# A change to a kernel

A Trainium2 kernel in raw Bass. Each change is traced through the code before it is run; then its result is given, and at the end why.

## The inputs

From the reference program:

~~~python
kernel_name = 'mk_seq_postln_d1_jaxref_r8_20844c'
_drawn_inputs = setup_inputs
def setup_inputs(seed: int=0):
    np.random.seed(seed)
    _w = jnp.asarray
    def _L0_attn_setup():
        import jax, jax.numpy as jnp
        import numpy as np
        HEADS = 16
        SEGS = 8
        def _rotate_half(x):
            x1, x2 = jnp.split(x, 2, axis=-1)
            return jnp.concatenate([-x2, x1], axis=-1)
        def _split_heads(t, h):
            b, n, dim = t.shape
            d = dim // h
            return t.reshape(b, n, h, d).transpose(0, 2, 1, 3).reshape(b * h, n, d)
        def _merge_heads(t, b, h):
            c, n, d = t.shape
            return t.reshape(b, h, n, d).transpose(0, 2, 1, 3).reshape(b, n, h * d)
        key = jax.random.key(seed)
        ks = jax.random.split(key, 5)
        b, n, dim = (2, 512, 128)
        x = jax.random.normal(ks[0], (b, n, dim), dtype=jnp.float32)
        w = lambda k: jax.random.normal(k, (dim, dim), dtype=jnp.float32) * 0.02
        return {'x': x, 'Wq': w(ks[1]), 'Wkv': w(ks[2]), 'Wo': w(ks[3]), 'bo': jnp.zeros((dim,), jnp.float32), 'Wo0': w(ks[4]), 'bo0': jnp.zeros((dim,), jnp.float32)}
    _L0_attn_in = _L0_attn_setup()
    def _L0_ffn_setup():
        import jax, jax.numpy as jnp
        import numpy as np
        B, S, H, F, E = (4, 256, 128, 512, 8)
        key = jax.random.key(seed)
        ks = jax.random.split(key, 8)
        s = 1.0 / np.sqrt(H)
        sf = 1.0 / np.sqrt(F)
        return {'x': jax.random.normal(ks[0], (B, S, H), jnp.float32), 'wr': jax.random.uniform(ks[1], (H, E), jnp.float32, -s, s), 'br': jax.random.uniform(ks[2], (E,), jnp.float32, -s, s), 'w1': jax.random.uniform(ks[3], (E, H, F), jnp.float32, -s, s), 'b1': jax.random.uniform(ks[4], (E, F), jnp.float32, -s, s), 'w2': jax.random.uniform(ks[5], (E, F, H), jnp.float32, -sf, sf), 'b2': jax.random.uniform(ks[6], (E, H), jnp.float32, -sf, sf)}
    _L0_ffn_in = _L0_ffn_setup()
    _d = {'L0_attn_x': _L0_attn_in['x'], 'L0_attn_Wq': _L0_attn_in['Wq'], 'L0_attn_Wkv': _L0_attn_in['Wkv'], 'L0_attn_Wo': _L0_attn_in['Wo'], 'L0_attn_bo': _L0_attn_in['bo'], 'L0_attn_Wo0': _L0_attn_in['Wo0'], 'L0_attn_bo0': _L0_attn_in['bo0'], 'L0_ffn_wr': _L0_ffn_in['wr'], 'L0_ffn_br': _L0_ffn_in['br'], 'L0_ffn_w1': _L0_ffn_in['w1'], 'L0_ffn_b1': _L0_ffn_in['b1'], 'L0_ffn_w2': _L0_ffn_in['w2'], 'L0_ffn_b2': _L0_ffn_in['b2']}
    _x0 = _d['L0_attn_x']
    _d['L0_attn_x'] = jax.random.normal(jax.random.fold_in(jax.random.key(seed), 1), (32, 256, 128), dtype=_x0.dtype)
    del _x0
    return _d
def setup_inputs(seed=0):
    import zlib
    import numpy as np
    out = dict(_drawn_inputs(seed))
    spreads = {'L0_attn_bo': (0.0, 0.1), 'L0_attn_bo0': (0.0, 0.1)}
    factors = {'L0_attn_Wq': 8.0,
     'L0_attn_Wkv': 2.697,
     'L0_attn_Wo': 2.929,
     'L0_attn_Wo0': 5.347,
     'L0_ffn_b1': 3.136}
    for name, (base, spread) in spreads.items():
        noise = np.random.default_rng([zlib.crc32(name.encode()), seed]).standard_normal(out[name].shape)
        drawn = base * np.exp(spread * noise) if base else spread * noise
        out[name] = jnp.asarray(drawn.astype(out[name].dtype))
    for name, factor in factors.items():
        out[name] = (out[name] * factor).astype(out[name].dtype)
    return out
~~~

## The kernel

This version passes the check below. Parts that the changes do not touch are left out, as marked.

~~~python
from contextlib import ExitStack
import numpy as np
import concourse.bass as bass
from concourse import mybir
F32 = mybir.dt.float32
BF16 = mybir.dt.bfloat16
I32 = mybir.dt.int32
ACT = mybir.ActivationFunctionType
ALU = mybir.AluOpType
AX = mybir.AxisListType
P = 128
BATCHES, SEQ, DIM = 32, 256, 128
HEADS, HD = 16, 8
SEG = 32
WIN = 2 * SEG
UNITS = BATCHES * SEQ // P
TOKENS = BATCHES * SEQ
EXPERTS, FF = 8, 512
CH = FF // P
ROW = DIM + 4
# ... lines 21 to 23 left out
MASKED = -1e30
EPS = 1e-5
SCALE = float(HD) ** -0.5
CF = {}
CB = {}
def _layout(table, widths):
    at = 0
    for name, w in widths:
# ... lines 32 to 38 stand in the diff
    f = np.zeros((P, NF), np.float32)
    b = np.zeros((P, NB), np.float32)
    def put(a, table, name, v):
        lo, hi = table[name]
        a[:, lo:hi] = np.broadcast_to(v, (P, hi - lo))
    p = np.arange(P)
    put(f, CF, "ident", np.eye(P))
    inv_freq = (np.float32(1.0) / np.float32(10000.0) ** (np.arange(0, HD, 2, dtype=np.float32) / np.float32(HD)))
    angle = np.arange(SEQ, dtype=np.float32)[:, None] * inv_freq.astype(np.float32)[None, :]
# ... lines 48 to 61 stand in the diff
    put(f, CF, "first", REGION * np.arange(8)[None])
    put(f, CF, "part", p[:, None])
    put(f, CF, "half", -0.5)
    put(f, CF, "upto", 128.0 * np.arange(64)[None])
    e = np.arange(8)
# ... lines 67 to 84 stand in the diff
    return f, b.astype(mybir.dt.np(BF16))
def layer(nc, x, wq, wkv, wo, bo, wo0, bo0, wr, br, w1, b1, w2, b2, cf, cb, out):
    ctx = ExitStack()
    with ctx:
        def sb(name, shape, dt=F32):
            return ctx.enter_context(nc.sbuf_tensor(name, shape, dt))
        def psum(name, shape):
            return ctx.enter_context(nc.psum_tensor(name, shape, F32))
        def sem(name):
            return ctx.enter_context(nc.semaphore(name))
        routed = nc.dram_tensor("routed_rows", [EXPERTS * REGION + P, ROW], F32).ap()
        x_rows = x.rearrange("b (c p) d -> b p c d", p=P)
# ... lines 97 to 103 stand in the diff
        w2_sb = sb("w2_sb", [P, EXPERTS * CH * P])
        bias_in = sb("bias_in", [EXPERTS, FF + P])
        bias_rest = sb("bias_rest", [EXPERTS, 2, FF + P])
        bias_part = sb("bias_part", [EXPERTS, 3, FF + P], BF16)
        bias3 = sb("bias3", [3, EXPERTS, FF + P], BF16)
        def cfs(name, rows=P):
            lo, hi = CF[name]
            return cf_sb[0:rows, lo:hi]
        def cbs(name, rows=P):
            lo, hi = CB[name]
            return cb_sb[0:rows, lo:hi]
        ident, ident_b = cfs("ident"), cbs("ident")
        mask = cbs("mask").rearrange("p (c n) -> p c n", c=2)
        pick = cbs("pick", 96).rearrange("p (c n) -> p c n", c=2)
        x_in = sb("x_in", [P, 2, 2, P])
        x_bias = sb("x_bias", [P, 4, P])
        xT = sb("xT", [P, 2, SEQ])
# ... lines 121 to 129 stand in the diff
        max_part = sb("max_part", [96, 2, P], BF16)
        prob = sb("prob", [P, 2, 1024])
        prob_t = sb("prob_t", [P, 2, 1024])
        tree = sb("tree", [P, 32, 16])
        tree2 = sb("tree2", [P, 32, 8])
        tree3 = sb("tree3", [P, 32, 4])
# ... lines 136 to 143 stand in the diff
        mean_part = sb("mean_part", [P, 2, 1])
        row = sb("row", [P, 4, ROW])
        x1T = sb("x1T", [P, 2, P])
# ... lines 147 to 169 left out
        S = psum("S", [P, 4, 512])
        O = psum("O", [P, 2, 512])
        B6 = psum("B6", [P, 512])
        B7 = psum("B7", [P, 512])
        weights_in, experts_in, biases_in, bias_parts_in = sem("weights_in"), sem("experts_in"), sem("biases_in"), sem("bias_parts_in")
# ... lines 175 to 184 stand in the diff
        shifted, prob_ready, prob_t_ready = sem("shifted"), sem("prob_ready"), sem("prob_t_ready")
        tree_step, key_sum_ready, total_made, inverse_ready, inverse_wide, inverse_copied = (
            sem(n) for n in ("tree_step", "key_sum_ready", "total_made", "inverse_ready", "inverse_wide", "inverse_copied"))
        values_made, headed_ready = sem("values_made"), sem("headed_ready")
        attn_made, resid_ready, stats_ready, mv_ready, veps_ready, inv_ready, rstd_ready = (
            sem(n) for n in ("attn_made", "resid_ready", "stats_ready", "mv_ready", "veps_ready", "inv_ready", "rstd_ready"))
        row_ready, x1T_made, x1T_ready, route_made = sem("row_ready"), sem("x1T_made"), sem("x1T_ready"), sem("route_made")
        score_ready, top_ready, at_top_ready, keyed_ready, ktop_ready, chosen_ready = (
            sem(n) for n in ("score_ready", "top_ready", "at_top_ready", "keyed_ready", "ktop_ready", "chosen_ready"))
        rank_made, place8_ready, place_prod_ready, place_ready, place_i_ready, base_ready = (
            sem(n) for n in ("rank_made", "place8_ready", "place_prod_ready", "place_ready", "place_i_ready", "base_ready"))
# ... lines 196 to 201 left out
        sum2_ready, stats2_ready, mv2_ready, veps2_ready, rstd2_ready, done_ready, token_ready = (
            sem(n) for n in ("sum2_ready", "stats2_ready", "mv2_ready", "veps2_ready", "rstd2_ready", "done_ready", "token_ready"))
        tile_out = [sem(f"tile_out{i}") for i in range(RING)]
        WEIGHTS = 16 * 11
        def held(eng, count):
            return count if isinstance(count, int) else eng.compute_val(count)
# ... lines 208 to 219 stand in the diff
        def tile_loop(eng, slot):
            for t in range(2 * RING):
                slot(t, t // RING, t, t, t % RING)
            with eng.Fori(2, TILES // RING - 1) as r:
# ... lines 224 to 231 left out
        def _(sp):
# ... lines 233 to 242 left out
            sp.dma_start(bo_sb[:, 1], bo.partition_broadcast(P)).then_inc(weights_in, 16)
            sp.dma_start(bo_sb[SEG:P, 0], bo.partition_broadcast(P - SEG)).then_inc(weights_in, 16)
            sp.dma_start(bo_sb[0:SEG, 0], bo0.partition_broadcast(SEG)).then_inc(weights_in, 16)
            sp.dma_start(bias_in[:, 0:FF], b1).then_inc(biases_in, 16)
            sp.dma_start(bias_in[:, FF:], b2).then_inc(biases_in, 16)
# ... lines 248 to 254 stand in the diff
            def load(batch, par):
                sp.wait_ge(x_bias_ready, batch - 1)
# ... lines 257 to 266 stand in the diff
            sp.wait_ge(pads_out, 16 * (EXPERTS + 1))
            def slot(t, r, lo, hi, j):
                if lo >= RING:
                    sp.wait_ge(sum2_ready, t - (RING - 1))
                    sp.wait_ge(token_ready, t - (RING - 1))
                at = sp.value_load(tile_row_i[0:1, bass.ds(t, 1)], min_val=0, max_val=EXPERTS * REGION)
                sp.dma_start(rows_in[:, j], routed[bass.ds(at, P), :]).then_inc(rows_loaded[j], 16)
            tile_loop(sp, slot)
            for i in range(RING):
                sp.wait_ge(tile_out[i], 16 * (TILES // RING))
        @block.tensor
        def _(pe):
            def turn_x(batch, par):
                pe.wait_ge(x_loaded[par], (batch // 2 + 1) * 16 if isinstance(batch, int) else batch * 8 + (8 if par else 16))
# ... lines 281 to 290 stand in the diff
                    mm = pe.transpose(B6[:, pair * P:(pair + 1) * P],
# ... lines 292 to 317 stand in the diff
                c, par = j % 2, j // 2
                nv, nx, nq = b + j // 2 + 1, b + j // 2 + 2, b + (j + 3) // 2
                prep_v = j % 2 == 0 and hi // 2 + 1 < BATCHES
                prep_x = j % 2 == 0 and hi // 2 + 2 < BATCHES
# ... lines 322 to 364 stand in the diff
                    pe.wait_ge(prob_ready, k + 1)
# ... lines 366 to 372 stand in the diff
                if lo >= 4 and j % 2 == 0:
                    rank(b + j // 2 - 2)
                totals(k)
# ... lines 376 to 382 stand in the diff
                for i in range(2):
                    mm = pe.matmul(B7[:, P + 8 * i:P + 8 * i + 8], x1T[:, i], wr_sb[:, :], start=True, stop=True)
                mm.then_inc(route_made, 1)
# ... lines 386 to 394 left out
            def values(k, b, lo, j):
# ... lines 396 to 399 left out
                if lo >= 1:
                    pe.wait_ge(headed_ready, k)
                if j % 2 == 0:
                    pe.wait_ge(v_ready, batches)
# ... lines 404 to 425 stand in the diff
                both = chosen[:, :, :].rearrange("p a e -> p (a e)")
                pe.matmul(B7[:, 0:16], cbs("below"), both, start=True, stop=False, skip_group_check=True)
                pe.matmul(B7[:, 8:16], cbs("ones"), chosen[:, 0], start=False, stop=True, skip_group_check=True)
# ... lines 429 to 465 stand in the diff
            def turn_rows(t, r, tlo, j):
                pe.wait_ge(rows_loaded[j], r * 16 + 16)
# ... lines 468 to 510 left out
            tile_loop(pe, tile_slot)
# ... lines 512 to 541 stand in the diff
                                  AX.X, ALU.max).then_inc(max_ready, 1)
            def max_parts(k, c, m, j):
                dst = max_part[:, c].rearrange("m (s b i) -> m s b i", s=2, b=2)
                def by_segment(a):
                    return a[:, :].rearrange("m (s i) -> m s i", s=2)
# ... lines 547 to 553 stand in the diff
                dve.wait_ge(neg_ready, k + 1)
                dve.tensor_copy(dst[0:32], wide(neg_max)).then_inc(part1_ready, 1)
                if m is not None:
# ... lines 557 to 565 left out
            def invert(u):
                dve.wait_ge(total_made, u + 1)
                dve.reciprocal(inverse[:, :], B7[0:32, P:P + WIN]).then_inc(inverse_ready, 1)
# ... lines 569 to 577 stand in the diff
                return a[:, :].unsqueeze(2).to_broadcast([P, 2, 8])
# ... lines 579 to 588 left out
            def key_experts(m):
                dve.wait_ge(at_top_ready, m + 1)
                dve.tensor_tensor(keyed[:, :, :], at_top[:, :, :], both(cfs("rev")), ALU.mult).then_inc(keyed_ready, 1)
# ... lines 592 to 601 left out
            def deviation_parts(u, c):
                dve.wait_ge(resid_ready, u + 1)
                dve.bn_stats(stats[:, :], resid[:, c]).then_inc(stats_ready, 1)
            def deviation(u, c):
                settled(dve)
                dve.wait_ge(stats_ready, u + 1)
                dve.bn_aggr(mean_var[:, c], stats[:, :]).then_inc(mv_ready, 1)
# ... lines 609 to 631 left out
            def slot(k, b, lo, hi, j):
# ... lines 633 to 636 left out
                prep_x = j % 2 == 0 and hi // 2 + 2 < BATCHES
                prep_q = j % 2 == 1 and (hi + 3) // 2 < BATCHES
                m = b + j // 2 - 2 if lo >= 4 and j % 2 == 0 else None
                placed = b + j // 2 - 2 if lo >= 5 and j % 2 else None
                if placed is not None:
                    positions.sent = 16 * (placed // 2) if isinstance(k, int) else b * 8 - 16
# ... lines 643 to 682 stand in the diff
                for step in (add_score, top_score, find_top, key_experts, top_key, one_hot):
# ... lines 684 to 756 left out
        def _(act):
            def copy_xT(batch, par):
                act.wait_ge(xT_made, batch + 1)
# ... lines 760 to 775 stand in the diff
                               scale=SCALE).then_inc(prob_ready, 1)
            def copy_x1T(m, read):
# ... lines 778 to 784 stand in the diff
                    act.wait_ge(row_out[ring], sent)
# ... lines 786 to 792 stand in the diff
                prep_v = j % 2 == 0 and hi // 2 + 1 < BATCHES
                prep_x = j % 2 == 0 and hi // 2 + 2 < BATCHES
                prep_q = j % 2 == 1 and (hi + 3) // 2 < BATCHES
                if lo >= 4 and j % 2 == 0:
# ... lines 797 to 819 stand in the diff
            copy_x1T(UNITS // 2 - 2, None)
            normalise(UNITS - 1, 1, 3, 16 * ((UNITS - 1) // 4))
            copy_x1T(UNITS // 2 - 1, None)
# ... lines 823 to 838 left out
        def _(pool):
# ... lines 840 to 845 left out
            for i in range(4):
                nc.gpsimd.tensor_copy(row[:, i, DIM:DIM + 1], cfs("tok")[:, i:i + 1]).then_inc(token_set, 1)
# ... lines 848 to 858 stand in the diff
            def add_bias(batch, par, blo):
                pool.wait_ge(x_loaded[par], (batch // 2 + 1) * 16 if isinstance(batch, int) else batch * 8 + (8 if par else 16))
                if blo >= 2:
                    pool.wait_ge(resid_ready, add_bias.used)
                nc.gpsimd.tensor_tensor(x_bias[:, 2 * par:2 * par + 2], x_in[:, par], bo_sb[:, :, :], ALU.add).then_inc(x_bias_ready, 1)
            def sum_keys(u, c):
                src = prob[:, c].rearrange("p (g k) -> p g k", k=SEG)
                steps = [src, tree[:, :, :], tree2[:, :, :], tree3[:, :, :], tree4[:, :, :]]
                pool.wait_ge(prob_ready, u + 1)
                for n in range(4):
                    w = SEG >> (n + 1)
                    nc.gpsimd.tensor_tensor(steps[n + 1], steps[n][:, :, 0:w], steps[n][:, :, w:2 * w], ALU.add).then_inc(tree_step, 1)
                    pool.wait_ge(tree_step, u * 4 + n + 1)
                nc.gpsimd.tensor_tensor(key_sum[:, :].unsqueeze(2), tree4[:, :, 0:1], tree4[:, :, 1:2], ALU.add).then_inc(key_sum_ready, 1)
            def inverse_deviation(u, c):
                units = held(pool, u + 1)
                settled(pool)
                pool.wait_ge(mv_ready, units)
                nc.gpsimd.tensor_scalar(mean_neg[:, c], mean_var[:, c, 0:1], -1.0, 0.0, ALU.mult, ALU.add)
                nc.gpsimd.tensor_scalar(veps[:, :], mean_var[:, c, 1:2], 1.0, EPS, ALU.mult, ALU.add).then_inc(veps_ready, 1)
                pool.wait_ge(veps_ready, units)
                nc.gpsimd.tensor_tensor(rstd[:, c], veps[:, :], cfs("half"), ALU.pow).then_inc(inv_ready, 1)
                pool.wait_ge(inv_ready, units)
                nc.gpsimd.tensor_tensor(mean_part[:, c], mean_neg[:, c], rstd[:, c], ALU.mult).then_inc(rstd_ready, 1)
            def send(u, m, ring, ulo):
# ... lines 884 to 894 left out
                nc.gpsimd.indirect_dma_start(out=routed, out_offset=bass.IndirectOffsetOnAxis(ap=place_i[:, ring:ring + 1], axis=0),
                                             in_=row[:, ring], in_offset=None).then_inc(row_out[ring], 16)
            def slot(k, b, lo, hi, j):
                c = j % 2
                nv, nx, nq = b + j // 2 + 1, b + j // 2 + 2, b + (j + 3) // 2
# ... lines 900 to 928 stand in the diff
            for e in range(EXPERTS):
# ... lines 930 to 937 left out
                nc.gpsimd.tensor_tensor(rstd2[:, j % 2], veps2[:, :], cfs("half"), ALU.pow).then_inc(rstd2_ready, 1)
# ... lines 939 to 971 left out
~~~

## The check

Each version is built for the chip and then run in the instruction-level simulator with its race detector on. The run must end, and the outputs must be finite and agree with the reference within bounds. A version can fail by a data race, a semaphore race, a deadlock, NaN or inf, wrong values, a read of memory that it has not written, or a refusal by the build. The simulator fills memory that was never written with NaN and refuses most reads of bytes that still belong to an earlier tile.

## Change 1, to the kernel above

~~~diff
--- before.py
+++ after.py
@@ -32,7 +32,7 @@
         table[name] = (at, at + w)
         at += w
     return at
-NF = _layout(CF, [("ident", P), ("cos", SEQ), ("sin", SEQ), ("own8", 8), ("pairs", WIN), ("heads", 2 * P), ("tok", 4),
+NF = _layout(CF, [("ident", P), ("cos", SEQ), ("sin", SEQ), ("own2", 2), ("pairs", WIN), ("heads", 2 * P), ("tok", 4),
                   ("rev", 8), ("first", 8), ("part", 1), ("half", 1), ("upto", 64), ("before", 64), ("tile", TILES)])
 NB = _layout(CB, [("ident", P), ("mask", 2 * 512), ("pick", 2 * 512), ("below", P), ("ones", P)])
 def constants():
@@ -48,14 +48,14 @@
     angle = np.concatenate([angle, angle], axis=-1).astype(np.float32)
     d = p % HD
     put(f, CF, "cos", np.cos(angle)[:, d].T)
-    put(f, CF, "sin", (np.sin(angle)[:, d] * np.where(d < HD // 2, -1.0, 1.0)[None, :]).T)
-    put(f, CF, "own8", (p[:, None] // HD % 8 == np.arange(8)[None]))
+    put(f, CF, "sin", (np.sin(angle)[:, d] * np.where(d < HD // 2, 1.0, -1.0)[None, :]).T)
+    put(f, CF, "own2", (p[:, None] // HD % 2 == np.arange(2)[None]))
     c = np.arange(WIN)
     put(f, CF, "pairs", (p[:, None] // 64 == c[None] // 32) & (p[:, None] % 32 == c[None] % 32))
     heads = np.zeros((P, 2, P), np.float32)
     for n in range(32):
-        half, pair, h = n // 16, n // 8 % 2, n % 8
-        heads[n, pair, (half * 8 + h) * HD:(half * 8 + h + 1) * HD] = 1.0
+        pair, h = n // HEADS, n % HEADS
+        heads[n, pair, h * HD:(h + 1) * HD] = 1.0
     put(f, CF, "heads", heads.reshape(P, -1))
     put(f, CF, "tok", p[:, None] + P * np.arange(4)[None])
     put(f, CF, "rev", 8.0 - np.arange(8)[None])
@@ -67,18 +67,17 @@
     put(f, CF, "before", (e[None, :] <= e[:, None]).reshape(1, 64))
     put(f, CF, "tile", np.arange(TILES)[None])
     put(b, CB, "ident", np.eye(P))
-    mask = np.zeros((P, 2, 2, 8, SEG), np.float32)
+    mask = np.zeros((P, 2, HEADS, SEG), np.float32)
     block, query = p // SEG % 2, p % SEG
     key = np.arange(SEG)
     causal = (block[:, None] == 1) & (key[None, :] > query[:, None])
-    mask += np.where(causal, MASKED, 0.0)[:, None, None, None, :]
-    mask[:SEG, 0, 0] = MASKED
+    mask += np.where(causal, MASKED, 0.0)[:, None, None, :]
+    mask[:SEG, 0] = MASKED
     put(b, CB, "mask", mask.reshape(P, -1))
-    pick = np.zeros((4, 32, 2, 2, 8, SEG), np.float32)
-    for half in range(2):
-        for pair in range(2):
-            for h in range(8):
-                pick[:3, half * 16 + pair * 8 + h, half, pair, h] = 1.0
+    pick = np.zeros((4, 32, 2, HEADS, SEG), np.float32)
+    for pair in range(2):
+        for h in range(HEADS):
+            pick[:3, pair * HEADS + h, pair, h] = 1.0
     put(b, CB, "pick", pick.reshape(P, -1))
     put(b, CB, "below", p[:, None] < p[None, :])
     put(b, CB, "ones", 1.0)
@@ -97,7 +96,7 @@
         out_rows = out.rearrange("b n d -> (b n) d")
         cf_sb, cb_sb = sb("cf_sb", [P, NF]), sb("cb_sb", [P, NB], BF16)
         wq_sb, wkv_sb, wo_sb, wo0_sb = (sb(n, [P, P]) for n in ("wq_sb", "wkv_sb", "wo_sb", "wo0_sb"))
-        wq_rot, wkv_rot = sb("wq_rot", [P, P]), sb("wkv_rot", [P, P])
+        wo_own, wo0_own = sb("wo_own", [P, 2, P]), sb("wo0_own", [P, 2, P])
         wr_sb, br_sb = sb("wr_sb", [P, 8]), sb("br_sb", [P, 8])
         bo_sb = sb("bo_sb", [P, 2, P])
         w1_sb = sb("w1_sb", [P, EXPERTS * FF])
@@ -121,9 +120,9 @@
         k_cos, k_sin, q_cos, q_sin = (sb(n, [P, SEQ]) for n in ("k_cos", "k_sin", "q_cos", "q_sin"))
         qT = sb("qT", [P, 2, SEQ])
         kv_win = sb("kv_win", [P, 2, 8, 2, SEG])
-        k_own = sb("k_own", [P, 2, 8, SEQ])
-        V_STEP = 4 * P + HD
-        v_own = sb("v_own", [P, 2, 4 * V_STEP])
+        k_own = sb("k_own", [P, 2, HEADS, SEQ])
+        V_STEP = 4 * P + 2 * HD
+        v_own = sb("v_own", [P, 2, 2 * V_STEP])
         row_max = sb("row_max", [P, 2, 32])
         neg_max, rest1 = sb("neg_max", [32, 64]), sb("rest1", [32, 64])
         part2 = sb("part2", [32, 64], BF16)
@@ -136,8 +135,8 @@
         tree4 = sb("tree4", [P, 32, 2])
         key_sum = sb("key_sum", [P, 32])
         inverse = sb("inverse", [32, 64])
-        inverse_sb = sb("inverse_sb", [P, P])
-        headed = sb("headed", [P, 2, P])
+        inverse_sb = sb("inverse_sb", [P, 2, P])
+        headed = sb("headed", [P, 2, 2, P])
         resid = sb("resid", [P, 2, P])
         stats, mean_var, veps, rstd = sb("stats", [P, 6]), sb("mean_var", [P, 2, 2]), sb("veps", [P, 1]), sb("rstd", [P, 2, 1])
         mean_neg = sb("mean_neg", [P, 2, 1])
@@ -175,10 +174,11 @@
         x_loaded = [sem(f"x_loaded{i}") for i in range(2)]
         setup_dve, setup_pool = sem("setup_dve"), sem("setup_pool")
         xT_made, xT_ready = sem("xT_made"), sem("xT_ready")
-        k_made, k_turned, k_ready, k_own_ready = sem("k_made"), sem("k_turned"), sem("k_ready"), sem("k_own_ready")
+        k_made, k_turned, k_added, k_ready, k_own_ready = (sem(n) for n in ("k_made", "k_turned", "k_added", "k_ready", "k_own_ready"))
         q_made, q_turned, q_ready = sem("q_made"), sem("q_turned"), sem("q_ready")
         v_made, v_ready = sem("v_made"), sem("v_ready")
         x_bias_ready = sem("x_bias_ready")
+        k_own_zero, rot_made = sem("k_own_zero"), sem("rot_made")
         scores_made, max_ready, max_turned = sem("scores_made"), sem("max_ready"), sem("max_turned")
         neg_ready, part1_ready, part2_ready, max_parts_ready = (
             sem(n) for n in ("neg_ready", "part1_ready", "part2_ready", "max_parts_ready"))
@@ -208,12 +208,12 @@
         def settled(eng):
             eng.wait_ge(setup_pool, 1)
         def unit_loop(eng, slot):
-            for k in range(8):
+            for k in range(12):
                 slot(k, k // 4 * 2, k, k, k % 4)
-            with eng.Fori(2, UNITS // 4 - 1) as r:
+            with eng.Fori(3, UNITS // 4 - 1) as r:
                 k0, b0 = eng.snap(r * 4), eng.snap(r * 2)
                 for j in range(4):
-                    slot(k0 + j, b0, 8, UNITS - 5, j)
+                    slot(k0 + j, b0, 12, UNITS - 5, j)
             for j in range(4):
                 k = UNITS - 4 + j
                 slot(k, UNITS // 2 - 2, k, k, j)
@@ -248,7 +248,7 @@
             sp.dma_start(w1_sb[:, :].rearrange("p (e f) -> p e f", e=EXPERTS), w1.rearrange("e h f -> h e f")).then_inc(experts_in, 16)
             sp.dma_start(w2_sb[:, :].rearrange("p (e c n) -> p e c n", e=EXPERTS, c=CH),
                          w2.rearrange("e (c p) n -> p e c n", p=P)).then_inc(experts_in, 16)
-            sp.wait_ge(setup_dve, 9)
+            sp.wait_ge(setup_dve, 7)
             for part in range(3):
                 sp.dma_start(bias3[part:part + 1].rearrange("a e n -> a (e n)"),
                              bias_part[:, part, :]).then_inc(bias_parts_in, 16)
@@ -257,10 +257,19 @@
                 sp.wait_ge(xT_made, batch - 1)
                 sp.dma_start(x_in[:, par], x_rows[bass.ds(batch, 1)].rearrange("b p c d -> (b p) c d")
                              if not isinstance(batch, int) else x_rows[batch]).then_inc(x_loaded[par], 16)
+            def spread_k(batch, par):
+                sp.wait_ge(k_added, batch + 1)
+                for h in range(HEADS):
+                    rows = slice(HD * h, HD * h + HD)
+                    sp.dma_start(k_own[rows, par, h].rearrange("p (s k) -> p s k", k=SEG), kv_win[rows, par, :, 1]).then_inc(k_own_ready, 16)
+            sp.wait_ge(k_own_zero, 1)
+            spread_k(0, 0)
+            spread_k(1, 1)
             with sp.Fori(1, BATCHES // 2) as r:
                 b0 = sp.snap(r * 2)
-                load(b0, 0)
-                load(b0 + 1, 1)
+                for par in range(2):
+                    load(b0 + par, par)
+                    spread_k(b0 + par, par)
             sp.wait_ge(table_ready, 1)
             for i in range(4):
                 sp.wait_ge(row_out[i], 16 * (UNITS // 4))
@@ -281,10 +290,9 @@
                 for c in range(2):
                     mm = pe.transpose(O[:, 0, c * P:(c + 1) * P], x_in[:, par, c], ident)
                 mm.then_inc(xT_made, 1)
-            def project(batch, par, w, w_rot, made):
+            def project(batch, par, w, made):
                 pe.wait_ge(xT_ready, batch + 1)
-                pe.matmul(B6[:, 0:SEQ], w[:, :], xT[:, par], start=True, stop=True)
-                pe.matmul(B6[:, SEQ:], w_rot[:, :], xT[:, par], start=True, stop=True).then_inc(made, 1)
+                pe.matmul(B6[:, 0:SEQ], w[:, :], xT[:, par], start=True, stop=True).then_inc(made, 1)
             def turn_v(batch, par):
                 pe.wait_ge(k_ready, batch + 1)
                 for pair in range(4):
@@ -292,26 +300,23 @@
                                       kv_win[:, par, 2 * pair:2 * pair + 2].rearrange("p s b k -> p (s b k)"), ident)
                 mm.then_inc(v_made, 1)
             def masks(c):
-                for half in range(2):
-                    pe.matmul(S[:, 2 * c + half], ident_b, mask[:, c], start=True, stop=False, skip_group_check=True)
+                for pair in range(2):
+                    pe.matmul(S[:, 2 * c + pair], ident_b, mask[:, min(c + pair, 1)], start=True, stop=False, skip_group_check=True)
             def scores(c, par, pair):
-                for half in range(2):
-                    rows = slice(64 * half, 64 * half + 64)
-                    for s2 in range(2):
-                        for blk in range(2):
-                            s = 4 * c + 2 * pair + s2
-                            if s - 1 + blk < 0:
-                                continue
-                            quad = 32 * (2 * s2 + blk)
-                            mm = pe.matmul(S[quad:quad + 32, 2 * c + half, 256 * pair:256 * pair + 256],
-                                           qT[rows, par, SEG * s:SEG * s + SEG],
-                                           k_own[rows, par, :, SEG * (s - 1 + blk):SEG * (s + blk)],
-                                           start=False, stop=False, skip_group_check=True)
+                for s2 in range(2):
+                    for blk in range(2):
+                        s = 4 * c + 2 * pair + s2
+                        if s - 1 + blk < 0:
+                            continue
+                        quad = 32 * (2 * s2 + blk)
+                        mm = pe.matmul(S[quad:quad + 32, 2 * c + pair], qT[:, par, SEG * s:SEG * s + SEG],
+                                       k_own[:, par, :, SEG * (s - 1 + blk):SEG * (s + blk)],
+                                       start=False, stop=False, skip_group_check=True)
                 if pair == 1:
                     mm.then_inc(scores_made, 1)
             def shift(c, ring):
-                for half in range(2):
-                    mm = pe.matmul(S[:, 2 * c + half], max_part[:, ring], pick[:, half], start=False, stop=True,
+                for pair in range(2):
+                    mm = pe.matmul(S[:, 2 * c + pair], max_part[:, ring], pick[:, pair], start=False, stop=True,
                                    skip_group_check=True)
                 mm.then_inc(shifted, 1)
             def slot(k, b, lo, hi, j):
@@ -322,43 +327,42 @@
                 prep_q = j % 2 == 1 and (hi + 3) // 2 < BATCHES
                 pe.wait_ge(max_ready, k + 1)
                 if lo >= 1:
-                    if j % 2 == 0 and (hi + 2) // 2 < BATCHES:
-                        pe.wait_ge(q_turned, nv + 1)
-                    elif j % 2 and (hi + 3) // 2 < BATCHES:
-                        pe.wait_ge(k_turned, nq + 1)
-                    elif j % 2 and (hi + 1) // 2 < BATCHES:
-                        pe.wait_ge(v_ready, nq)
+                    pe.wait_ge(inverse_ready, k)
+                if lo >= 5 and j % 2:
+                    pe.wait_ge(base_ready, b + (j - 1) // 2 - 1)
                 if lo >= 4 and j % 2 == 0:
                     turn_rows_of_pair(b + j // 2 - 2, j)
-                pe.transpose(B6[0:32, 0:P], row_max[:, c], ident).then_inc(max_turned, 1)
+                pe.transpose(B7[0:32, 0:P], row_max[:, c], ident).then_inc(max_turned, 1)
                 if hi + 1 < UNITS:
                     if j % 2 == 1:
-                        batches = held(pe, b + (j + 1) // 2 + 1)
+                        batches, spread = held(pe, b + (j + 1) // 2 + 1), held(pe, (b + (j + 1) // 2 + 1) * (16 * HEADS))
                         settled(pe)
                         pe.wait_ge(q_ready, batches)
-                        pe.wait_ge(k_own_ready, batches)
+                        pe.wait_ge(k_own_ready, spread)
                     scores((c + 1) % 2, (j + 1) // 2 % 2, 0)
                 if lo >= 1:
-                    if lo >= 5 and j % 2:
-                        pe.wait_ge(base_ready, b + (j - 1) // 2 - 1)
+                    pe.wait_ge(neg_ready, k + 1)
+                    if lo >= 4 and j % 2 == 0:
+                        pe.wait_ge(x1T_ready, b + j // 2 - 1)
                     spread_inverse(k - 1)
-                if hi + 1 < UNITS:
-                    scores((c + 1) % 2, (j + 1) // 2 % 2, 1)
                 if lo >= 4 and j % 2 == 0:
                     pe.wait_ge(inverse_copied, k)
                     route(b + j // 2 - 2)
                 pe.wait_ge(max_parts_ready, k + 1)
                 shift(c, c)
-                if prep_v and lo >= 4:
-                    pe.wait_ge(x1T_ready, b + j // 2 - 1)
+                if hi + 1 < UNITS:
+                    scores((c + 1) % 2, (j + 1) // 2 % 2, 1)
                 if prep_v:
+                    if lo >= 1:
+                        pe.wait_ge(q_turned, nv + 1)
                     turn_v(nv, (j // 2 + 1) % 2)
                 if prep_x:
                     if lo >= 1:
                         pe.wait_ge(headed_ready, k)
                     turn_x(nx, j // 2 % 2)
                 if prep_q:
-                    project(nq, (j + 3) // 2 % 2, wq_sb, wq_rot, q_made)
+                    pe.wait_ge(k_turned, nq + 1)
+                    project(nq, (j + 3) // 2 % 2, wq_sb, q_made)
                 if lo >= 1:
                     output(k - 1, (c + 1) % 2, b + j // 2 - 1 if lo >= 4 and j % 2 == 0 else None)
                 if hi + 2 < UNITS:
@@ -366,7 +370,7 @@
                     masks(c)
                 if prep_x:
                     pe.wait_ge(v_ready, nv + 1)
-                    project(nx, j // 2 % 2, wkv_sb, wkv_rot, k_made)
+                    project(nx, j // 2 % 2, wkv_sb, k_made)
                 values(k, b, lo, j)
                 if lo >= 1:
                     pe.wait_ge(resid_ready, k)
@@ -376,7 +380,7 @@
             def turn_rows_of_pair(m, ring):
                 pe.wait_ge(row_ready, 2 * m + 2)
                 for i in range(2):
-                    mm = pe.transpose(B6[:, P * (i + 1):P * (i + 2)], row[:, ring + i, 0:P], ident)
+                    mm = pe.transpose(B7[:, P * (i + 1):P * (i + 2)], row[:, ring + i, 0:P], ident)
                 mm.then_inc(x1T_made, 1)
             def route(m):
                 pe.wait_ge(x1T_ready, m + 1)
@@ -404,22 +408,24 @@
                 for s2 in range(2):
                     rows = slice(64 * s2, 64 * s2 + 64)
                     for pair in range(2):
-                        for h in range(4):
+                        for a in range(2):
                             for g in range(4):
-                                v_at = V_STEP * h - HD * h + P * (2 * c + pair) + 32 * g
-                                p_at = 512 * (g // 2) + 256 * pair + 128 * (g % 2) + 32 * h
-                                mm = pe.matmul(O[32 * g:32 * g + 32, s2, 32 * pair:32 * pair + 32],
-                                               v_own[rows, par, v_at:v_at + 32], prob_t[rows, c, p_at:p_at + 32],
-                                               start=(h == 0), stop=(h == 3))
+                                v_at = (V_STEP - 2 * HD) * a + P * (2 * c + pair) + 32 * g
+                                p_at = 512 * pair + 128 * g + 64 * a
+                                mm = pe.matmul(O[32 * g:32 * g + 32, s2, 0:P].rearrange("p (h r i) -> p h r i", h=2, r=2)[:, :, pair],
+                                               v_own[rows, par, v_at:v_at + 32], prob_t[rows, c, p_at:p_at + 64],
+                                               start=(a == 0), stop=(a == 1))
                 mm.then_inc(values_made, 1)
             def output(u, c, scored):
                 pe.wait_ge(headed_ready, u + 1)
                 pe.wait_ge(inverse_copied, u + 1)
                 if scored is not None:
                     pe.wait_ge(score_ready, scored)
-                mm = pe.matmul(B7[:, 0:P], headed[:, c], wo_sb[:, :], start=True, stop=True)
+                for h in range(2):
+                    mm = pe.matmul(B7[:, 0:P], headed[:, c, h], wo_own[:, h], start=(h == 0), stop=(h == 1))
                 if c == 0:
-                    mm = pe.matmul(B7[0:SEG, 0:P], headed[:, c, 0:SEG], wo0_sb[:, :], start=True, stop=True)
+                    for h in range(2):
+                        mm = pe.matmul(B7[0:SEG, 0:P], headed[:, c, h, 0:SEG], wo0_own[:, h], start=(h == 0), stop=(h == 1))
                 mm.then_inc(attn_made, 1)
             def rank(m):
                 pe.wait_ge(chosen_ready, m + 1)
@@ -429,37 +435,38 @@
                 pe.matmul(B7[:, 16:24], cbs("ones"), chosen[:, 0], start=True, stop=False, skip_group_check=True)
                 pe.matmul(B7[:, 16:24], cbs("ones"), chosen[:, 1], start=False, stop=True, skip_group_check=True).then_inc(rank_made, 1)
             pe.wait_ge(weights_in, WEIGHTS)
-            pe.wait_ge(setup_dve, 3)
+            pe.wait_ge(setup_dve, 1)
             turn_x(0, 0)
-            project(0, 0, wkv_sb, wkv_rot, k_made)
+            project(0, 0, wkv_sb, k_made)
             turn_x(1, 1)
             pe.wait_ge(k_turned, 1)
-            project(0, 0, wq_sb, wq_rot, q_made)
+            project(0, 0, wq_sb, q_made)
             masks(0)
             masks(1)
             pe.wait_ge(q_turned, 1)
             turn_v(0, 0)
             pe.wait_ge(v_ready, 1)
-            project(1, 1, wkv_sb, wkv_rot, k_made)
-            pe.wait_ge(k_own_ready, 1)
+            project(1, 1, wkv_sb, k_made)
+            pe.wait_ge(k_own_ready, 16 * HEADS)
             pe.wait_ge(q_ready, 1)
             scores(0, 0, 0)
             scores(0, 0, 1)
             pe.wait_ge(k_turned, 2)
-            project(1, 1, wq_sb, wq_rot, q_made)
+            project(1, 1, wq_sb, q_made)
             pe.wait_ge(q_turned, 2)
             unit_loop(pe, slot)
             last = UNITS - 1
+            pe.wait_ge(inverse_ready, UNITS)
             pe.wait_ge(base_ready, UNITS // 2 - 2)
             spread_inverse(last)
             pe.wait_ge(inverse_copied, UNITS)
             output(last, 1, None)
             for m in (UNITS // 2 - 2, UNITS // 2 - 1):
-                turn_rows_of_pair(m, m % 2 * 2)
                 if m == UNITS // 2 - 2:
                     pe.wait_ge(resid_ready, UNITS)
                 else:
                     pe.wait_ge(base_ready, m)
+                turn_rows_of_pair(m, m % 2 * 2)
                 route(m)
                 rank(m)
             ones3 = cbs("ones", 3)
@@ -512,30 +519,31 @@
             second_product(TILES - 1, TILES - 1, RING - 1)
         @block.vector
         def _(dve):
+            dve.memset(k_own[:, :, :, :].rearrange("p a h n -> p (a h n)"), 0.0).then_inc(k_own_zero, 1)
             dve.wait_ge(weights_in, WEIGHTS)
-            for w, w_rot in ((wq_sb, wq_rot), (wkv_sb, wkv_rot)):
-                src = w[:, :].rearrange("p (h t d) -> p h t d", h=HEADS, t=2)
-                dst = w_rot[:, :].rearrange("p (h t d) -> p h t d", h=HEADS, t=2)
-                dve.tensor_copy(dst[:, :, 0], src[:, :, 1])
-                dve.tensor_copy(dst[:, :, 1], src[:, :, 0]).then_inc(setup_dve, 1)
+            for h in range(2):
+                dve.tensor_scalar(wo_own[:, h], wo_sb[:, :], cfs("own2")[:, h:h + 1], None, ALU.mult)
+                dve.tensor_scalar(wo0_own[:, h], wo0_sb[:, :], cfs("own2")[:, h:h + 1], None, ALU.mult)
             dve.tensor_copy(base[:, 1], cfs("first")).then_inc(setup_dve, 1)
             dve.memset(max_part[:, :, :], 0.0).then_inc(setup_dve, 1)
             dve.wait_ge(biases_in, 32)
             dve.tensor_copy(bias_part[:, 0], bias_in[:, :]).then_inc(setup_dve, 1)
-            dve.wait_ge(setup_dve, 5)
+            dve.wait_ge(setup_dve, 3)
             dve.tensor_tensor(bias_rest[:, 0], bias_in[:, :], bias_part[:, 0], ALU.subtract).then_inc(setup_dve, 1)
-            dve.wait_ge(setup_dve, 6)
+            dve.wait_ge(setup_dve, 4)
             dve.tensor_copy(bias_part[:, 1], bias_rest[:, 0]).then_inc(setup_dve, 1)
-            dve.wait_ge(setup_dve, 7)
+            dve.wait_ge(setup_dve, 3)
             dve.tensor_tensor(bias_rest[:, 1], bias_rest[:, 0], bias_part[:, 1], ALU.subtract).then_inc(setup_dve, 1)
-            dve.wait_ge(setup_dve, 8)
+            dve.wait_ge(setup_dve, 4)
             dve.tensor_copy(bias_part[:, 2], bias_rest[:, 1]).then_inc(setup_dve, 1)
-            def turn(batch, made, turned, free, by_cos, by_sin, blo):
+            def turn(batch, made, turned, free, by_cos, by_sin, blo, turns):
                 dve.wait_ge(made, batch + 1)
                 if blo >= 1:
                     dve.wait_ge(free, batch)
+                dve.tensor_tensor(by_sin[:, :], B6[:, 0:SEQ], cfs("sin"), ALU.mult).then_inc(rot_made, 1)
                 dve.tensor_tensor(by_cos[:, :], B6[:, 0:SEQ], cfs("cos"), ALU.mult)
-                dve.tensor_tensor(by_sin[:, :], B6[:, SEQ:], cfs("sin"), ALU.mult).then_inc(turned, 1)
+                dve.wait_ge(rot_made, turns)
+                dve.stream_shuffle(by_sin[:, :], by_sin[:, :], [i ^ (HD // 2) for i in range(32)]).then_inc(turned, 1)
             def row_maximum(u, c):
                 dve.wait_ge(scores_made, u + 1)
                 dve.tensor_reduce(row_max[:, c], S[:, 2 * c:2 * c + 2].rearrange("p a (g k) -> p (a g) k", k=SEG),
@@ -547,7 +555,7 @@
                 def wide(a):
                     return by_segment(a).unsqueeze(2).to_broadcast([32, 2, 2, SEG])
                 dve.wait_ge(max_turned, k + 1)
-                dve.tensor_reduce(by_segment(neg_max), B6[0:32, 0:P].rearrange("m (s b i) -> m s i b", s=2, b=2),
+                dve.tensor_reduce(by_segment(neg_max), B7[0:32, 0:P].rearrange("m (s b i) -> m s i b", s=2, b=2),
                                   AX.X, ALU.max, negate=True).then_inc(neg_ready, 1)
                 if m is not None:
                     pick_places(m)
@@ -569,9 +577,10 @@
             def divide(u, c):
                 dve.wait_ge(inverse_copied, u + 1)
                 dve.wait_ge(values_made, u + 1)
-                dve.tensor_tensor(headed[:, c].rearrange("p (r s i) -> p s r i", r=2, s=2),
-                                  O[:, :, 0:WIN].rearrange("p s (r i) -> p s r i", r=2),
-                                  inverse_sb[:, :].rearrange("p (r s i) -> p s r i", r=2, s=2), ALU.mult).then_inc(headed_ready, 1)
+                dve.tensor_tensor(headed[:, c].rearrange("p h (r s i) -> p s (h r) i", r=2, s=2),
+                                  O[:, :, 0:P].rearrange("p s (q i) -> p s q i", i=SEG),
+                                  inverse_sb[:, :, :].rearrange("p h (r s i) -> p s (h r) i", r=2, s=2),
+                                  ALU.mult).then_inc(headed_ready, 1)
             def both(a):
                 return a.unsqueeze(1).to_broadcast([P, 2, 8])
             def all8(a):
@@ -643,40 +652,37 @@
                 max_parts(k, c, placed, j)
                 if lo >= 1:
                     divide(k - 1, o)
+                if lo >= 1 and j % 2 == 0 and (hi + 2) // 2 < BATCHES:
+                    turn(nv, q_made, q_turned, q_ready, q_cos, q_sin, 2, k + 3)
+                if prep_q:
+                    turn(nq, k_made, k_turned, k_ready, k_cos, k_sin, 2, k + 4)
                 if m is not None:
                     add_score(m)
-                if hi + 1 < UNITS:
-                    row_maximum(k + 1, o)
-                if m is not None:
                     top_score(m)
                 turn_probs(k, c)
                 if m is not None:
                     find_top(m)
+                if hi + 1 < UNITS:
+                    row_maximum(k + 1, o)
+                if m is not None:
+                    key_experts(m)
                 if lo >= 1:
                     add_residual.batch = b + (j - 1) // 2
                     add_residual(k - 1, o, (j - 1) % 4)
                 if m is not None:
-                    key_experts(m)
-                if lo >= 1:
-                    deviation_parts(k - 1, o)
-                if m is not None:
                     top_key(m)
-                if lo >= 1:
-                    deviation(k - 1, o)
-                if m is not None:
                     one_hot(m)
-                if prep_x:
-                    turn(nx, k_made, k_turned, k_ready, k_cos, k_sin, 2)
-                if prep_q:
-                    turn(nq, q_made, q_turned, q_ready, q_cos, q_sin, 2)
                 invert(k)
                 if m is not None:
                     add_places(m, j // 2)
-            turn(0, k_made, k_turned, k_ready, k_cos, k_sin, 0)
-            turn(0, q_made, q_turned, q_ready, q_cos, q_sin, 0)
-            turn(1, k_made, k_turned, k_ready, k_cos, k_sin, 1)
+                if lo >= 1:
+                    deviation_parts(k - 1, o)
+                    deviation(k - 1, o)
+            turn(0, k_made, k_turned, k_ready, k_cos, k_sin, 0, 1)
+            turn(0, q_made, q_turned, q_ready, q_cos, q_sin, 0, 2)
+            turn(1, k_made, k_turned, k_ready, k_cos, k_sin, 1, 3)
             row_maximum(0, 0)
-            turn(1, q_made, q_turned, q_ready, q_cos, q_sin, 1)
+            turn(1, q_made, q_turned, q_ready, q_cos, q_sin, 1, 4)
             unit_loop(dve, slot)
             last = UNITS - 1
             def choose_and_place(m):
@@ -760,16 +766,9 @@
                 act.copy(xT[:, par], O[:, 0, 0:SEQ]).then_inc(xT_ready, 1)
             def copy_v(batch, par):
                 act.wait_ge(v_made, batch + 1)
-                act.copy(v_own[:, par].rearrange("p (h x) -> p h x", h=4)[:, :, 0:4 * P]
-                         .rearrange("p h (q r) -> p h q r", r=32)[:, :, :, 0:HD],
-                         B6[:, :].rearrange("p (q h d) -> p h q d", h=4, d=HD)).then_inc(v_ready, 1)
-            def spread_k(batch, par, heads):
-                act.wait_ge(k_ready, batch + 1)
-                for h in heads:
-                    ins = act.activation(k_own[:, par, h].rearrange("p (s k) -> p s k", s=8), kv_win[:, par, :, 1],
-                                         ACT.Copy, scale=cfs("own8")[:, h:h + 1])
-                if heads[-1] == 7:
-                    ins.then_inc(k_own_ready, 1)
+                act.copy(v_own[:, par].rearrange("p (a x) -> p a x", a=2)[:, :, 0:4 * P]
+                         .rearrange("p a (q r) -> p a q r", r=32)[:, :, :, 0:2 * HD],
+                         B6[:, :].rearrange("p (q a d) -> p a q d", a=2, d=2 * HD)).then_inc(v_ready, 1)
             def exponentials(u, c):
                 act.wait_ge(shifted, u + 1)
                 act.activation(prob[:, c], S[:, 2 * c:2 * c + 2].rearrange("p a n -> p (a n)"), ACT.Exp,
@@ -778,7 +777,7 @@
                 act.wait_ge(x1T_made, m + 1)
                 if read is not None:
                     act.wait_ge(neg_ready, read)
-                act.copy(x1T[:, :].rearrange("p a n -> p (a n)"), B6[:, P:3 * P]).then_inc(x1T_ready, 1)
+                act.copy(x1T[:, :].rearrange("p a n -> p (a n)"), B7[:, P:3 * P]).then_inc(x1T_ready, 1)
             def normalise(u, c, ring, sent):
                 act.wait_ge(rstd_ready, u + 1)
                 if sent is not None:
@@ -786,7 +785,7 @@
                 act.activation(row[:, ring, 0:P], resid[:, c], ACT.Identity, bias=mean_part[:, c], scale=rstd[:, c]).then_inc(row_ready, 1)
             def copy_inverse(u):
                 act.wait_ge(inverse_wide, u + 1)
-                act.copy(inverse_sb[:, :], B7[:, 0:P]).then_inc(inverse_copied, 1)
+                act.copy(inverse_sb[:, :, :], B7[:, 0:P].unsqueeze(1).to_broadcast([P, 2, P])).then_inc(inverse_copied, 1)
             def slot(k, b, lo, hi, j):
                 c = j % 2
                 nv, nx, nq = b + j // 2 + 1, b + j // 2 + 2, b + (j + 3) // 2
@@ -797,23 +796,17 @@
                     copy_x1T(b + j // 2 - 2, k + 1)
                 if lo >= 1:
                     copy_inverse(k - 1)
-                if lo >= 2:
-                    normalise(k - 2, c, (j + 2) % 4, None if lo < 6 else 16 * ((k - 2) // 4) if isinstance(k, int)
-                              else b * 8 + (-16 if j < 2 else 0))
-                if prep_q:
-                    spread_k(nq, (j + 3) // 2 % 2, range(5))
                 exponentials(k, c)
                 if prep_v:
                     copy_v(nv, (j // 2 + 1) % 2)
                 if prep_x:
                     copy_xT(nx, j // 2 % 2)
-                if prep_q:
-                    spread_k(nq, (j + 3) // 2 % 2, range(5, 8))
+                if lo >= 2:
+                    normalise(k - 2, c, (j + 2) % 4, None if lo < 6 else 16 * ((k - 2) // 4) if isinstance(k, int)
+                              else b * 8 + (-16 if j < 2 else 0))
             copy_xT(0, 0)
             copy_xT(1, 1)
             copy_v(0, 0)
-            spread_k(0, 0, range(8))
-            spread_k(1, 1, range(8))
             unit_loop(act, slot)
             copy_inverse(UNITS - 1)
             normalise(UNITS - 2, 0, 2, 16 * ((UNITS - 2) // 4))
@@ -848,11 +841,13 @@
             nc.gpsimd.tensor_scalar(pad[:, DIM:DIM + 1], cfs("part"), 1.0, float(TOKENS), ALU.mult, ALU.add).then_inc(setup_pool, 1)
             pool.wait_ge(setup_pool, 5)
             pool.dma_start(routed[EXPERTS * REGION:EXPERTS * REGION + P, :], pad[:, :]).then_inc(pads_out, 16)
-            def add_k(batch, par):
+            def add_k(batch, par, previous):
+                cos, sin = (a[:, :].rearrange("p (s k) -> p s k", k=SEG) for a in (k_cos, k_sin))
                 pool.wait_ge(k_turned, batch + 1)
-                by_seg = [a[:, :].rearrange("p (s k) -> p s k", k=SEG) for a in (k_cos, k_sin)]
-                nc.gpsimd.tensor_tensor(kv_win[:, par, :, 1], by_seg[0], by_seg[1], ALU.add)
-                nc.gpsimd.tensor_tensor(kv_win[:, par, 1:, 0], by_seg[0][:, 0:7], by_seg[1][:, 0:7], ALU.add).then_inc(k_ready, 1)
+                if previous:
+                    nc.gpsimd.tensor_tensor(kv_win[:, par, 1:, 0], cos[:, 0:7], sin[:, 0:7], ALU.add).then_inc(k_ready, 1)
+                else:
+                    nc.gpsimd.tensor_tensor(kv_win[:, par, :, 1], cos, sin, ALU.add).then_inc(k_added, 1)
             def add_q(batch, par):
                 pool.wait_ge(q_turned, batch + 1)
                 nc.gpsimd.tensor_tensor(qT[:, par], q_cos[:, :], q_sin[:, :], ALU.add).then_inc(q_ready, 1)
@@ -900,29 +895,32 @@
                 prep_v = j % 2 == 0 and hi // 2 + 1 < BATCHES
                 prep_x = j % 2 == 0 and hi // 2 + 2 < BATCHES
                 prep_q = j % 2 == 1 and (hi + 3) // 2 < BATCHES
+                if lo >= 2:
+                    inverse_deviation(k - 2, c)
+                if lo >= 1 and prep_v:
+                    add_k(nv, (j // 2 + 1) % 2, True)
+                if lo >= 5:
+                    send.sent = (16 * ((k - 5) // 4) if isinstance(k, int) else b * 8 - (32 if j < 1 else 16))
+                    send(k - 5, b + (j - 5) // 2, (j - 5) % 4, k - 5 if isinstance(k, int) else 4)
+                if lo >= 1 and prep_v:
+                    add_q(nv, (j // 2 + 1) % 2)
+                if prep_q:
+                    add_k(nq, (j + 3) // 2 % 2, False)
+                sum_keys(k, c)
                 if j % 2 and hi + 1 < UNITS:
                     add_bias.used = k - 1
                     add_bias(b + (j + 1) // 2, (j + 1) // 2 % 2, (lo + 1) // 2)
-                if lo >= 5 and j % 2:
-                    for i in range(2):
-                        send.sent = 16 * ((k - 5 + i) // 4) if isinstance(k, int) else b * 8 - 16
-                        send(k - 5 + i, b + j // 2 - 2, j - 1 + i, k - 5 + i if isinstance(k, int) else 4)
-                sum_keys(k, c)
-                if lo >= 1:
-                    inverse_deviation(k - 1, (c + 1) % 2)
-                if prep_x:
-                    add_k(nx, j // 2 % 2)
-                if prep_q:
-                    add_q(nq, (j + 3) // 2 % 2)
-            add_k(0, 0)
-            add_q(0, 0)
-            add_bias(0, 0, 0)
-            add_k(1, 1)
-            add_q(1, 1)
+            for batch in range(2):
+                add_k(batch, batch, False)
+                add_k(batch, batch, True)
+                add_q(batch, batch)
+                if batch == 0:
+                    add_bias(0, 0, 0)
             unit_loop(pool, slot)
             last = UNITS - 1
+            inverse_deviation(last - 1, 0)
             inverse_deviation(last, 1)
-            for u in range(last - 3, UNITS):
+            for u in range(last - 4, UNITS):
                 send.sent = 16 * (u // 4)
                 send(u, u // 2, u % 4, u)
             pool.wait_ge(pad_at_ready, 1)
~~~

### Trace

1. Hunks in order.
 - Constants: `own8` becomes `own2`; the signs of `sin` flip; `heads`, `mask` and `pick` are laid out by pair and 16 heads.
 - Buffers: `wq_rot`/`wkv_rot` go and `wo_own`/`wo0_own` come; `k_own`, `v_own`, `inverse_sb` and `headed` change shape.
 - Semaphores: `k_added`, `k_own_zero` and `rot_made` are new.
 - `unit_loop` peels 12 units.
 - SP: waits for `setup_dve` 7, and `spread_k` moves here as eight DMAs per batch.
 - PE: `project` is one matmul, `scores` contracts all partitions, row-max and row transposes move from B6 to B7, waits are reordered, and `output` takes two matmuls.
 - DVE: setup is renumbered, `turn` gains a shuffle, and the slot is reordered.
 - ACT: `spread_k` is removed and `normalise` moves later.
 - Pool: `add_k` splits, and `inverse_deviation` and `send` are shifted.

2. Rotation. `by_sin` at d+4 holds x[d+4]·(-sin), and the shuffle with `i ^ (HD // 2)` moves it to d. For d in the upper half it brings +x[d-4]·sin. The angles of d and d+4 are equal, so the result matches rotate-half. The index list stays within 32 partitions. This closes on arithmetic.

3. SP's `setup_dve` total. The DVE increments are: `base` copy 1, `max_part` memset 2, `bias_part[:, 0]` 3, `bias_rest[:, 0]` 4, `bias_part[:, 1]` 5, `bias_rest[:, 1]` 6, `bias_part[:, 2]` 7. `sp.wait_ge(setup_dve, 7)` matches the final value.

4. The waits inside that chain.
 - `dve.wait_ge(setup_dve, 3)` precedes `bias_rest[:, 0]`, which reads `bias_part[:, 0]` (value 3). Correct.
 - `dve.wait_ge(setup_dve, 4)` precedes `bias_part[:, 1]`, which reads `bias_rest[:, 0]` (value 4). Correct.
 - Next comes `dve.wait_ge(setup_dve, 3)` before `dve.tensor_tensor(bias_rest[:, 1], bias_rest[:, 0], bias_part[:, 1], ALU.subtract)`. The operand `bias_part[:, 1]` is finished only at value 5. The queue has already seen 4, so waiting for 3 holds nothing.
 - Then `dve.wait_ge(setup_dve, 4)` precedes the copy of `bias_rest[:, 1]`, which is finished at 6. Again nothing is held.
 The old numbers 5, 6, 7, 8 less two are 3, 4, 5, 6; the code has 3, 4, 3, 4.

5. Does the Vector queue's order close this? The Trainium skill's VectorE page says that the pipeline drain between operations is not a fence for a same-engine read after a write, and it reports stale tails in a consumer that directly follows its producer. Here the producer and the consumer are adjacent with no other Vector operation between them. No other semaphore is waited on there. Two read-after-write pairs are therefore unordered, on every schedule.

6. `turn` counts `rot_made`. The prologue makes turns 1 to 4 with waits 1 to 4. Slot 0 makes none, since `lo >= 1` fails and j is even. Slot 1 turns K of batch 2: fifth turn, wait k+4 = 5, correct. Slot 2 turns Q of batch 2: sixth turn, wait k+3 = 5. That value was already reached by slot 1, so the shuffle is not held for its own multiply. Slot 3 is the seventh, with wait 7. A middle slot k = 20 is turn 24 but waits for 23. Every even slot is one short. The `by_cos` multiply lies between producer and shuffle, which lowers the chance of stale bytes but leaves no semaphore edge. A second missing order of the same kind.

7. `k_own_ready`. Each `spread_k` raises it by 8·16 = 128. PE's first wait is `pe.wait_ge(k_own_ready, 16 * HEADS)`. Can batch 1's DMAs contribute first? PE issues `project(1, 1, wkv_sb, k_made)` before that wait, so Pool can reach `k_added` 2 and SP can issue `spread_k(1, 1)` while batch 0's DMAs are still in flight. `spread_k(1, 1)` waits only on `k_added`. The Trainium skill's DMA page says that two DMAs in flight on one semaphore can fill each other's count, so 128 does not prove that batch 0 has landed. This is a possible semaphore race, met later than step 4. For batch 2, DVE's turn follows `divide(0)`, which needs `inverse_copied`, and PE's `spread_inverse(0)` follows the 256 wait; that case closes.

8. `k_own` zeros. `k_own_zero` is waited on by SP before its first spread, and the DMAs write only rows 8h to 8h+7 of head h, so the other rows stay zero. Each batch parity rewrites the same rows, so the zeros survive.

9. `wo_own` is written before the `base` copy that raises `setup_dve` to 1, and PE waits for 1 before anything. PE's first read of it is `output(0)` in slot 1, behind `headed_ready`, which comes from DVE far later. Closed by that wait.

10. Value layout. `V_STEP - 2 * HD` is 512, so a = 1 starts at 512 while its data starts at 528: column 512 + 32q + 16 holds the upper 16 dims, which puts the second head pair in the upper half of each 32-row group. `p_at` steps by 64 per two heads. Consistent with `own2`, which keeps the proper head of each pair at output.

11. Startup for a hang. PE's `k_own_ready` 128 needs `k_added` 1 and `k_own_zero`, both produced without waiting on PE's scores; SP reaches `spread_k` after `setup_dve` 7, which DVE sets before its first turn. SP's earlier x loads are in lines left out. No cycle shows in the printed startup lines.

12. Weighing. The bias-split pair of step 4 comes in setup, before any turn or score, and is unordered on every schedule. Step 6 is the same kind from slot 2 on. Step 7 is a semaphore race at the first score and is the main rival. The race detector is expected to stop at `bias_part[:, 1]` written and read by DVE with no effective wait, so the forecast is a data race.

Verdict before the run: it fails with a data race (chance of passing: 5 in 100).

### Result

The version failed with a data race.

~~~text
RaceCondition: Single-core race (core 0)
READ(bias_part) without proper synchronization with prior op WRITE(bias_part) which is DVE instruction #10, but this READ is only synchronized with DVE instructions through #9.
Prior Instruction I-5127 : DVE TensorCopy wait:S[setup_dve]>=4 out=[dt.bfloat16@bias_part_set+640:[[1920, 8], [1, 640]]] in=[dt.float32@bias_rest_set:[[1280, 8], [1, 640]]]  update:S[setup_dve]++1
Current Instruction I-5129 : DVE TensorTensor wait:S[setup_dve]>=3 out=[dt.float32@bias_rest_set+640:[[1280, 8], [1, 640]]] in=[dt.float32@bias_rest_set:[[1280, 8], [1, 640]], dt.bfloat16@bias_part_set+640:[[1920, 8], [1, 640]]] op=AluOpType.subtract  update:S[setup_dve]++1
~~~

## Trying a fix

Step 4 found it: I-5129, the `bias_rest[:, 1]` subtract, waits for `setup_dve` 3 while I-5127, DVE #10, completes `bias_part[:, 1]` only at 5. The next wait needs 6. Steps 6 and 7 name further missing orders, mended too: `rot_made` k + 4, and SP holding `spread_k(1, 1)`.

~~~diff
--- before.py
+++ after.py
@@ -265,4 +265,5 @@
             sp.wait_ge(k_own_zero, 1)
             spread_k(0, 0)
+            sp.wait_ge(k_own_ready, 16 * HEADS)
             spread_k(1, 1)
             with sp.Fori(1, BATCHES // 2) as r:
@@ -533,7 +534,7 @@
             dve.wait_ge(setup_dve, 4)
             dve.tensor_copy(bias_part[:, 1], bias_rest[:, 0]).then_inc(setup_dve, 1)
-            dve.wait_ge(setup_dve, 3)
+            dve.wait_ge(setup_dve, 5)
             dve.tensor_tensor(bias_rest[:, 1], bias_rest[:, 0], bias_part[:, 1], ALU.subtract).then_inc(setup_dve, 1)
-            dve.wait_ge(setup_dve, 4)
+            dve.wait_ge(setup_dve, 6)
             dve.tensor_copy(bias_part[:, 2], bias_rest[:, 1]).then_inc(setup_dve, 1)
             def turn(batch, made, turned, free, by_cos, by_sin, blo, turns):
@@ -654,5 +655,5 @@
                     divide(k - 1, o)
                 if lo >= 1 and j % 2 == 0 and (hi + 2) // 2 < BATCHES:
-                    turn(nv, q_made, q_turned, q_ready, q_cos, q_sin, 2, k + 3)
+                    turn(nv, q_made, q_turned, q_ready, q_cos, q_sin, 2, k + 4)
                 if prep_q:
                     turn(nq, k_made, k_turned, k_ready, k_cos, k_sin, 2, k + 4)
~~~

Waits 5 and 6 match the producers' counts. From slot 1 to slot 60 each slot makes one turn, number k + 4, so both parities agree. The SP wait for 128 needs only batch 0's own eight DMAs, so it adds no cycle, and batch 1's increments then follow the counted ones. The main risk is a further missing order among the moved B7 uses or in left-out lines, which the setup fault hid. Chance of passing: 77 in 100.

The patched version passed the check.

The run confirms the four edits together. The patch cures the fault; no run, on a chip or otherwise, tested the `rot_made` or SP hunk alone, so neither is proven needed. The SP hunk gives up the overlap of the first two spreads. The forecast's "128" and "eight DMAs" are wrong: `HEADS` is 16, so batch 0 issues sixteen DMAs and the added wait is for 256.

## Why change 1 failed

The Trainium skill's VectorE page decides the case: the drain after an operation does not make a same-engine read after a write safe. Before the change, waits for 7 and 8 protected these two pairs. The tensor read measured stale there read only the tail of the producer's tile; this one starts at the first column, so harm on a chip is possible but not shown.

The trace in hindsight. Steps 4 and 5 decided it. Steps 1, 7 and 11 miscount the spread: `HEADS` is 16, so each `spread_k` issues sixteen DMAs, not eight, and raises `k_own_ready` by 256, not 128; PE's first wait is for 256 and the one in slot 1 is for 512. Step 7's argument stands with those numbers. The first run stopped before the second pair of step 4 and before the faults of steps 6 and 7. The patched version mends all of them at once, so no run showed any of these three by itself. Step 11 leaned on left-out lines; the patched version ended in the simulator with one more wait on SP, which bears out that its startup has no cycle.

To carry over. When instructions that raise a semaphore are added, removed or moved, recount every later wait on it against the increment of the instruction that the wait must follow, consecutive operations of one engine included.
